# A change to a kernel

A Trainium2 kernel in raw Bass. Each change is traced through the code before it is run; then its result is given, and at the end why.

## The inputs

From the reference program:

~~~python
kernel_name = 'mk_audio_tower_d1_tok_audfeat256_r4_e2b839'
~~~

The reference program's inputs, by name, type and shape:

~~~text
x: float32 [64, 1, 10240]
L0_tok_conv0_w: float32 [128, 1, 10]
L0_tok_conv0_b: float32 [128]
L0_tok_conv1_w: float32 [128, 128, 8]
L0_tok_conv1_b: float32 [128]
L0_tok_conv2_w: float32 [128, 128, 4]
L0_tok_conv2_b: float32 [128]
L0_tok_conv3_w: float32 [128, 128, 4]
L0_tok_conv3_b: float32 [128]
L0_tok_n0_w: float32 [128]
L0_tok_n0_b: float32 [128]
L0_tok_n1_w: float32 [128]
L0_tok_n1_b: float32 [128]
L0_tok_n2_w: float32 [128]
L0_tok_n2_b: float32 [128]
L0_tok_n3_w: float32 [128]
L0_tok_n3_b: float32 [128]
L0_tok_n4_w: float32 [128]
L0_tok_n4_b: float32 [128]
L0_tok_mlp_w1: float32 [128, 512]
L0_tok_mlp_b1: float32 [512]
L0_tok_mlp_w2: float32 [512, 512]
L0_tok_mlp_b2: float32 [512]
L0_tok_mlp_w3: float32 [512, 1]
L0_tok_mlp_b3: float32 [1]
L0_attn_Wq: float32 [64, 64]
L0_attn_bq: float32 [64]
L0_attn_Wk: float32 [64, 64]
L0_attn_bk: float32 [64]
L0_attn_Wv: float32 [64, 64]
L0_attn_bv: float32 [64]
L0_ffn_route_id: int32 [64]
L0_ffn_Wi: float32 [128, 64]
L0_ffn_bi: float32 [128]
L0_ffn_Wr: float32 [2, 16, 128, 128]
L0_ffn_br: float32 [2, 16, 128]
L0_ffn_Ws: float32 [2, 1, 128, 128]
L0_ffn_bs: float32 [2, 1, 128]
L0_ffn_Wo: float32 [64, 128]
L0_ffn_bo: float32 [64]
~~~

## The kernel

This version passes the check below. Parts that the changes do not touch are left out, as marked.

~~~python
from contextlib import ExitStack
import concourse.bass as bass
from concourse import mybir
F32 = mybir.dt.float32
F32R = mybir.dt.float32r
BF16 = mybir.dt.bfloat16
I32 = mybir.dt.int32
ALU = mybir.AluOpType
ACT = mybir.ActivationFunctionType
AX = mybir.AxisListType
P = 128
B = 64
L = 10240
EPS = 1e-5
TEMP = 1e-5
T0, T1, T2, T3 = 2048, 512, 256, 128
K0, STR0 = 10, 5
LPAD = L + 6
GS = 4
NG = B // GS
HALF = T0 // 2
XW = STR0 * (HALF - 1) + K0 + 0
NTAP = K0 + 1
# ... lines 24 to 34 left out
EW = P + 1
D = 64
CB, CG, CN = 0, 3, 6
CG4, CN4, CM1, CM2, CW3, CBQ, CBK, CBI = 9, 10, 11, 15, 19, 23, 24, 25
NCOLS = 26
FAR = 1e30
W = 4
# ... lines 42 to 53 left out
FULL = conv_tiles(LOOP_FROM)
FULLN = norm_tiles(LOOP_FROM)
def before(g, tiles, full_from):
# ... lines 57 to 67 left out
def waits_behind(eng, sem, count, *others):
    others = [(s, c if isinstance(c, int) else eng.compute_val(c)) for s, c in others]
    eng.wait_ge(sem, count)
    for s, c in others:
        until(eng, s, c)
def each_iteration(eng, step, before_last=None):
# ... lines 74 to 82 left out
CHUNKS = 4
CH = HALF // CHUNKS
# ... lines 85 to 103 left out
def has(g, what):
    if not isinstance(g, int):
        return True
    return {"conv1": g < NG, "conv2": 0 <= g - 1 < NG, "conv3": 0 <= g - 2 < NG, "next": g + 1 < NG,
            "batch": 0 <= g - 1 and g <= LAST}[what]
def tiles_of(g, tiles, full):
    return tiles(g) if isinstance(g, int) else full
def audio_kernel(nc, a, out):
    with ExitStack() as ctx:
        F = ctx.enter_context(nc.sbuf_tensor("F", [P, B * T3], F32))
# ... lines 114 to 126 stand in the diff
    with ExitStack() as ctx:
        def sb(name, shape, dt=F32, at=None):
            return (at or ctx).enter_context(nc.sbuf_tensor(name, shape, dt))
        def sem(name):
            return outer.enter_context(nc.semaphore(name))
        convs = ctx.enter_context(ExitStack())
# ... lines 133 to 158 left out
            S = sb("S", [P, SR, 3, CH], BF16, st)
# ... lines 160 to 168 left out
        with ExitStack() as cv:
# ... lines 170 to 176 left out
            N = sb("N", [P, NRING, T1], F32, cv)
            AF = sb("AF", [P, NRING, T1], F32, cv)
        scratch = nc.dram_tensor("scratch", (ROWS, B * T0), BF16, kind="Internal").ap()
# ... lines 180 to 190 left out
        turned = sem("turned")
# ... lines 192 to 233 left out
        block = ctx.enter_context(nc.Block())
        @block.sync
        def _(sp):
            sp.dma_start(wraw[:, :, :], a["wconv"]).then_inc(w_in, 16)
            x = a["xpad"]
            halves = bass.AP(x.tensor, x.offset, [(LPAD, B), (STR0 * HALF, 2), (1, XW)])
            sp.dma_start(xs[:, :], halves).then_inc(x_in, 16)
            sp.wait_ge(tg_clear, 1)
            sp.wait_ge(gram_act, 1)
            for t in range(0, BLK, 2):
                sp.dma_start(TG[STR0 * t:STR0 * t + K0, t, :], Gs[0:K0, :]).then_inc(tg_in, 16)
            bias_row = Gs[K0:K0 + 1, :].unsqueeze(1).broadcast_to([1, BLK, NTAP])
            sp.dma_start(TG[BW:BW + 1, :, :], bias_row).then_inc(tg_in, 16)
            sp.wait_ge(ones_set, 2)
            for i in range(3 * NTAP, ROWS):
                sp.dma_start(scratch[i, :].rearrange("(p t) -> p t", p=P), ones_bf[:, :]).then_inc(ones_out, 16)
            for m in range(CHUNKS * NTAP):
                c, k = divmod(m, NTAP)
                sp.wait_ge(low_ready, m + 1)
                dst = scratch[k:3 * NTAP:NTAP, :].rearrange("i (p c t) -> c p i t", p=P, c=CHUNKS)[c]
                sp.dma_start(dst, S[:, m % SR, :, :]).then_inc(rows_out[m % SR], 16)
            sp.wait_ge(ones_out, 16 * (ROWS - 3 * NTAP))
            for i in range(SR):
                sp.wait_ge(rows_out[i], 16 * len(range(i, CHUNKS * NTAP, SR)))
            def load(clip, slot):
                for q in range(3):
                    src = scratch[:, bass.ds(clip * T0, T0)]
                    sp.dma_start(R[ROWS * q:ROWS * (q + 1), slot, :], src).then_inc(r_in[slot], 16)
            for s in range(4):
                load(s, s)
            with sp.Fori(0, NG - 1) as i:
                for s in range(4):
                    sp.wait_ge(conv0_done, i * 16 + (4 * s + 4))
                    load(i * 4 + (4 + s), s)
            sp.wait_ge(conv0_done, B * 4)
            for dst, name in ((raw1, "mlp1"), (raw2, "mlp2")):
                sp.dma_start(dst, a[name]).then_inc(mlp_in, 16)
        @block.gpsimd
        def _(pool):
            pool.wait_ge(x_in, 16)
            W = STEP_T * STR0
            def stage(i):
                for d in range(2):
                    waits_behind(pool, x_in, 16, (turned, i * 2 + (d - 1)))
                    nc.gpsimd.tensor_copy(xst[:, d, 0:W + 5], xs[:, bass.ds(i * (2 * W) + d * W, W + 5)]).then_inc(staged, 1)
# ... lines 279 to 284 left out
            def borders0(clip, slot):
                waits_behind(pool, x_in, 16, (h0_low, clip * 4 + 4), (conv1_done, clip - 1))
# ... lines 287 to 290 left out
            def square(g, par, n, tile):
# ... lines 292 to 296 left out
                nc.gpsimd.tensor_tensor(sqf[:, :], y, y, ALU.mult).then_inc(sq_done, 1)
# ... lines 298 to 311 left out
            def step(g, par):
                tiles = tiles_of(g, conv_tiles, FULL)
                norms = tiles_of(g, norm_tiles, FULLN)
                if has(g, "conv1"):
                    for s in range(3):
                        borders0(g * 4 + (s + 1), (s + 1) % 2)
                        square(g, par, s, tiles[s])
                first = 3 if has(g, "conv1") else 0
                squares = [lambda n=n: square(g, par, n, tiles[n]) for n in range(first, len(tiles))]
                edges = [lambda n=n: borders(g, n, norms[n]) for n in range(len(norms))]
                for f in edges[:2]:
                    f()
                if has(g, "conv1"):
                    order = edges[2:4] + squares[:1] + edges[4:]
                    if has(g, "next"):
                        order += [lambda: borders0(g * 4 + 4, 0)]
                    order += squares[1:]
                else:
                    order = edges[2:] + squares
                for work in order:
                    work()
            each_iteration(pool, step)
        @block.scalar
        def _(act):
# ... lines 336 to 355 left out
            def roots(c):
                act.wait_ge(inv_ready, c + 1)
                part = slice(c * CH, (c + 1) * CH)
# ... lines 359 to 371 left out
            def centre(g, par, n, tile):
# ... lines 373 to 375 left out
                src = CONV[bank_of(tile)]
# ... lines 377 to 380 left out
                bias = bc[:, level - 1:level]
# ... lines 382 to 384 left out
            def relu(g, par, n, tile):
# ... lines 386 to 389 left out
                src = N[:, slot, :]
                if level == 3:
                    dst = F[:, bass.ds((g - 3) * (GS * T3), GS * T3)]
                elif level == 1:
                    src = src.rearrange("p (q r) -> p r q", r=2)
                    dst = AF[:, slot, :].rearrange("p (r q) -> p r q", r=2)
                else:
                    src = src.rearrange("p (s q r) -> p r s q", r=2, s=2)
                    dst = AF[:, slot, :].rearrange("p (r s q) -> p r s q", r=2, s=2)
                if level != 3:
                    until(act, al_done, splits_before(g) + max(n - NRING + 1, 0))
                nc.scalar.activation(dst, src, ACT.Relu, scale=cols[:, CG + level - 1:CG + level],
                                     bias=cols[:, CN + level - 1:CN + level]).then_inc(relu_done, 1)
# ... lines 403 to 405 left out
            def step(g, par):
                tiles = tiles_of(g, conv_tiles, FULL)
                norms = tiles_of(g, norm_tiles, FULLN)
                conv1 = has(g, "conv1")
                if conv1:
                    for s in range(2):
                        for r in range(4):
                            relu0(g * 4 + (s + 1), (s + 1) % 2, r)
                        centre(g, par, s, tiles[s])
                if has(g, "batch"):
                    act.wait_ge(iv_done, g * 4)
                    until(act, parts_done, g * 5 - 8)
                    nc.scalar.activation(rs[:, :], iv[:, :], ACT.Sqrt).then_inc(rs_done, 1)
                if conv1:
                    for r in range(4):
                        relu0(g * 4 + 3, 1, r)
                    centre(g, par, 2, tiles[2])
                relus = [lambda n=n: relu(g, par, n, norms[n]) for n in range(len(norms))]
                centres = [lambda n=n: centre(g, par, n, tiles[n]) for n in range(3 if conv1 else 0, len(tiles))]
                ahead = [lambda r=r: relu0(g * 4 + 4, 0, r) for r in range(4)] if conv1 and has(g, "next") else []
                if conv1:
                    order = relus[:4] + centres[:1] + ahead[:1] + relus[4:5] + ahead[1:2] + relus[5:6] + centres[1:2] \
                        + relus[6:] + ahead[2:] + centres[2:]
                else:
                    order = relus + centres
                for work in order:
                    work()
            each_iteration(act, step)
        @block.vector
        def _(dve):
# ... lines 436 to 495 left out
            def inverse(c):
                part = slice(c * CH, (c + 1) * CH)
# ... lines 498 to 524 left out
            def split(g, par, n, tile):
# ... lines 526 to 531 left out
                if level == 1:
                    src = AF[:, slot, :].rearrange("p (r q) -> p r q", r=2)
                    hi, lo = (A1[:, part, :, s, 1:T2 + 1] for part in range(2))
                    until(dve, conv2_done, (g - 1) * 2)
                else:
                    src = AF[:, slot, :].rearrange("p (r s q) -> p r s q", r=2, s=2)
# ... lines 538 to 544 left out
            def step(g, par):
# ... lines 546 to 601 left out
        def _(pe):
            pe.wait_ge(c0_in, 16)
            pe.wait_ge(ones_set, 1)
            nc.tensor.matmul(bank[4][:, 0:NTAP], onesC[:, :], c0[:, :], start=True, stop=True).then_inc(gram_steps, 1)
            pe.wait_ge(gram_steps, 2)
            nc.tensor.matmul(bank[5][0:NTAP, 0:NTAP], c0c[:, :], c0c[:, :], start=True, stop=True).then_inc(gram_steps, 1)
# ... lines 608 to 611 left out
            def turn(i, d):
                waits_behind(pe, const_in, 80, (staged, i * 2 + (d + 1)), (xt0_ready, i * 2 + (d - 1)))
# ... lines 614 to 616 left out
                mm.then_inc(turned, 1)
# ... lines 618 to 660 left out
            def conv_small(g, level, s, fill):
# ... lines 662 to 664 left out
                first, buf, w = (8, A1, T2) if level == 2 else (12, A2, T3)
                dst = CONV[bank_of(tile)]
# ... lines 667 to 705 left out
            def step(g, par):
# ... lines 707 to 756 left out
            each_iteration(pe, step)
MLP_ORDER = ((2, 0), (1, 0), (1, 1), (2, 1), (1, 2), (1, 3), (2, 2), (2, 3))
PASSES = ((0, 0), (0, 1), (1, 0))
def mlp_order(i):
    return [t for t in MLP_ORDER if t[0] == 2 or not isinstance(i, int) or i + 1 < NG]
def mlp_before(i):
    return i * 8 + KC
def mlp_steps(eng, step):
    step(0, 0)
    step(1, 1)
    with eng.Fori(1, NG // 2 - 1) as i:
        for d in range(2):
# ... lines 769 to 775 stand in the diff
        def sb(name, shape, dt=F32):
            return ctx.enter_context(nc.sbuf_tensor(name, shape, dt))
        def sem(name):
            return outer.enter_context(nc.semaphore(name))
# ... lines 780 to 784 left out
        Lrow = sb("Lrow", [2, B * T3])
        mlp_setup = sem("mlp_setup")
        f_high = sem("f_high")
        f_low = sem("f_low")
        z_sums = sem("z_sums")
        z_gelu = sem("z_gelu")
        z_high = sem("z_high")
# ... lines 792 to 805 stand in the diff
                act.wait_ge(z_sums, n + 1)
                until(act, z_low, n - 3)
                b = CM1 + m if layer == 1 else CM2 + m
                nc.scalar.activation(Z[:, at, :], bank[at][:, :], ACT.Gelu, bias=cols[:, b:b + 1]).then_inc(z_gelu, 1)
            def logits(i, par):
                act.wait_ge(logit_sums, i * KC + KC)
                nc.scalar.activation(Lrow[:, bass.ds(i * DM, DM)], bank[4 + par][0:2, :], ACT.Copy).then_inc(logit_rows, 1)
            for m in range(KC):
                gelu(m, m, 1, m)
# ... lines 815 to 820 stand in the diff
            logits(NG - 1, (NG - 1) % 2)
        @block.vector
        def _(dve):
            def split_f(i, par):
                nc.vector.tensor_copy(Fp[:, par, 0, :], F[:, bass.ds(i * DM, DM)]).then_inc(f_high, 1)
                dve.wait_ge(f_high, i + 1)
                nc.vector.tensor_tensor(Fp[:, par, 1, :], F[:, bass.ds(i * DM, DM)], Fp[:, par, 0, :].bitcast(F32),
                                        ALU.subtract).then_inc(f_low, 1)
            def split_z(n, at, hi, lo):
# ... lines 830 to 832 left out
                nc.vector.tensor_tensor(lo, Z[:, at, :], hi.bitcast(F32), ALU.subtract).then_inc(z_low, 1)
# ... lines 834 to 836 left out
            nc.vector.tensor_tensor(W2[:, 1], raw2, W2[:, 0].bitcast(F32), ALU.subtract).then_inc(mlp_setup, 1)
# ... lines 838 to 840 left out
            def step(i, par):
                for j, (layer, m) in enumerate(mlp_order(i)):
                    n = mlp_before(i) + j
                    if layer == 1:
                        split_z(n, j % KC, Z1[:, 1 - par, 0, m, :], Z1[:, 1 - par, 1, m, :])
# ... lines 846 to 851 stand in the diff
        @block.tensor
        def _(pe):
            def chunk(n, at, layer, m, par):
                until(pe, z_gelu, n - 3)
                k = 0
                depth = 1 if layer == 1 else KC
                for kc in range(depth):
                    for w, x in PASSES:
# ... lines 860 to 863 left out
                        mm = nc.tensor.matmul(bank[at][:, :], lhs, rhs, start=(k == 0), stop=(k == 3 * depth - 1))
# ... lines 865 to 878 left out
            def step(i, par):
                order = mlp_order(i)
                for j, (layer, m) in enumerate(order):
                    n = mlp_before(i) + j
                    if j == 0:
                        pe.wait_ge(z_low, KC if isinstance(i, int) and i == 0 else i * 8 + 2)
                    if (layer, m) == (1, 0):
                        pe.wait_ge(f_low, i + 2)
                    chunk(n, j % KC, layer, m, par if layer == 2 else 1 - par)
                    if j == 0 and not (isinstance(i, int) and i == 0):
# ... lines 889 to 906 stand in the diff
        wi = sb("wi", [P, P])
# ... lines 908 to 925 stand in the diff
        sd = sb("sd", [P, W, 3, 3, GS])
        Xn = sb("Xn", [P, W, 2, P])
        H0 = sb("H0", [P, W, GS, D])
        Xc = sb("Xc", [P, W, 2, GS, D])
        Xa = sb("Xa", [P, W, 2, GS, D])
# ... lines 931 to 935 left out
        psum_ = sb("prob_sums", [P, W, 2, GS])
        PT = sb("PT", [P, W, GS, P])
        H1 = sb("H1", [P, W, GS, D])
        H1b = sb("H1b", [P, W, GS, D])
# ... lines 940 to 954 stand in the diff
        stats = [sem(f"stats{i}") for i in range(3)]
        moments = [sem(f"moments{i}") for i in range(3)]
        var_eps = [sem(f"var_eps{i}") for i in range(3)]
        root = [sem(f"root{i}") for i in range(3)]
# ... lines 959 to 978 left out
        h1_ready = sem("h1_ready")
# ... lines 980 to 982 left out
        experts_in = [sem(f"experts_in{h}") for h in range(W)]
        out_done = sem("out_done")
        o_ready = sem("o_ready")
        stored = [sem(f"stored{h}") for h in range(W)]
# ... lines 987 to 993 stand in the diff
        def each_round(eng, steps, behind_first=None):
            one = rounds(steps)
            one(0, ("attention",))
            if behind_first:
                behind_first()
            with eng.Fori(1, ROUNDS) as k:
                one(k, ("attention", "experts"))
            one(ROUNDS, ("experts",))
        def att(h):
            return bank[h]
        def exp(h):
            return bank[W + h]
# ... lines 1006 to 1013 stand in the diff
                sp.dma_start(dst, a[name]).then_inc(tail_in, 16)
            sp.wait_ge(experts_sum, 3)
            def fetch(k, h):
                sp.wait_ge(hidden_ready[2], k * W + (h + 1))
                for c in range(GS):
                    e = sp.value_load(route[0:1, bass.ds(k * (W * GS) + (h * GS + c), 1)], min_val=0, max_val=NE - 1)
                    for l in range(2):
                        sp.dma_start(GW[:, h, c, l, :], wx[:, l, bass.ds(e, 1), :].rearrange("p o w -> p (o w)"))\
                            .then_inc(experts_in[h], 16)
            with sp.Fori(0, NG // W) as k:
                for h in range(W):
                    fetch(k, h)
                for h in range(W):
                    sp.wait_ge(o_ready, k * W + (h + 1))
                    dst = out[bass.ds(k * (W * GS) + h * GS, GS)].rearrange("b c d -> c b d")
                    sp.dma_start(dst, O[:, h]).then_inc(stored[h], 16)
            for h in range(W):
# ... lines 1031 to 1078 stand in the diff
                    .then_inc(ft_ready, 1)
            def root_of(norm, n):
                def f(q, h):
                    act.wait_ge(var_eps[norm], q + 1)
                    nc.scalar.activation(sd[:, h, norm, 1, 0:n], sd[:, h, norm, 0, 0:n], ACT.Sqrt).then_inc(root[norm], 1)
                return f
            def first(q, h):
                act.wait_ge(norm_turned[0], q + 1)
                nc.scalar.activation(H0[:, h].rearrange("p b n -> p (b n)"), att(h)[:, 0:GS * D], ACT.Relu,
                                     scale=cols[:, CG4:CG4 + 1], bias=cols[:, CN4:CN4 + 1]).then_inc(h0_ready, 1)
            def turned(i):
                def f(q, h):
                    act.wait_ge(norm_turned[1 + i], q + 1)
                    nc.scalar.activation(XT[:, h, i].rearrange("p a c -> p (a c)"), (att, exp)[i](h)[:, 0:2 * P], ACT.Copy)\
                        .then_inc(xt_ready[i], 1)
                return f
            def queries_keys(q, h):
                act.wait_ge(qk_done, q + 1)
                for i, b in ((0, CBQ), (1, CBK)):
                    nc.scalar.activation(QK[:, h, i].rearrange("p a c -> p (a c)"), att(h)[:, i * 2 * P:(i + 1) * 2 * P],
                                         ACT.Identity, bias=cols[:, b:b + 1]).then_inc(qk_ready, 1)
            def probs(q, h):
                act.wait_ge(shift_ready, q + 1)
                for c in range(GS):
                    nc.scalar.activation(PR[:, h, c, :], att(h)[:, c * P:(c + 1) * P], ACT.Exp, scale=D ** -0.5,
                                         bias=mx[:, h, 1, c:c + 1], accum_out=psum_[:, h, 0, c:c + 1])\
# ... lines 1105 to 1109 left out
            def hidden0(q, h):
                act.wait_ge(hidden_done[0], q + 1)
                nc.scalar.activation(HF[:, h, 0].rearrange("p b c -> p (b c)"), exp(h)[:, :], ACT.Relu,
                                     bias=cols[:, CBI:CBI + 1]).then_inc(hidden_ready[0], 1)
            def hidden(l):
                def f(q, h):
                    act.wait_ge(hidden_done[1 + l], q + 1)
                    for c in range(GS):
                        clip = (c % 2) * 2 + c // 2
                        ins = nc.scalar.activation(HF[:, h, 1 + l, c, :], exp(h)[:, c * P:(c + 1) * P], ACT.Relu,
                                                   bias=GW[:, h, clip, l, P:EW])
# ... lines 1121 to 1143 stand in the diff
                    for j in range(n):
                        nc.vector.bn_stats(st[:, h, norm, j, :], src(h, j)).then_inc(stats[norm], 1)
                def aggr(q, h):
                    waits_behind(dve, tail_in, 128, (stats[norm], q * n + n))
                    for j in range(n):
                        nc.vector.bn_aggr(mv[:, h, norm, j, :], st[:, h, norm, j, :]).then_inc(moments[norm], 1)
                def eps(q, h):
                    dve.wait_ge(moments[norm], q * n + n)
                    nc.vector.tensor_scalar(sd[:, h, norm, 0, 0:n], mv[:, h, norm, 0:n, 1], unbias, EPS, ALU.mult, ALU.add)\
                        .then_inc(var_eps[norm], 1)
                def inv(q, h):
                    dve.wait_ge(root[norm], q + 1)
                    nc.vector.reciprocal(sd[:, h, norm, 2, 0:n], sd[:, h, norm, 1, 0:n]).then_inc(invroot[norm], 1)
                return [stat, aggr, eps, inv]
            def norm_pooled(q, h):
                dve.wait_ge(invroot[0], q + 1)
                for j in range(2):
                    nc.vector.tensor_scalar(Xn[:, h, j, :], att(h)[:, j * P:(j + 1) * P], mv[:, h, 0, j, 0:1],
                                            sd[:, h, 0, 2, j:j + 1], ALU.subtract, ALU.mult).then_inc(normed[0], 1)
            def layer_norm(i, src):
                def centre(q, h):
                    nc.vector.tensor_tensor(Xc[:, h, i], src(h), mv[:, h, 1 + i, :, 0:1].broadcast_to([P, GS, D]),
                                            ALU.subtract).then_inc(centred[i], 1)
# ... lines 1167 to 1173 left out
            def values(q, h):
                dve.wait_ge(qkv_done, q + 1)
                nc.vector.tensor_tensor(Vt[:, h], att(h)[:, 0:2 * P].rearrange("p (a c) -> p a c", a=2),
                                        bv[:, :].unsqueeze(1).broadcast_to([P, 2, P]), ALU.add).then_inc(v_ready, 1)
# ... lines 1178 to 1181 left out
            def shift(q, h):
                dve.wait_ge(max_done, q + 1)
                nc.vector.tensor_scalar(mx[:, h, 1, :], mx[:, h, 0, :], -D ** -0.5, None, ALU.mult).then_inc(shift_ready, 1)
            def inv_sums(q, h):
                dve.wait_ge(probs_ready, q * GS + GS)
                nc.vector.reciprocal(psum_[:, h, 1, :], psum_[:, h, 0, :]).then_inc(inv_sum, 1)
            def residual(q, h):
# ... lines 1189 to 1193 left out
                ins.then_inc(h1_ready, 1)
            def with_bias(q, h):
                dve.wait_ge(h1_ready, q + (1 + W))
                nc.vector.tensor_tensor(H1b[:, h], H1[:, h], bo[:, :].unsqueeze(1).broadcast_to([P, GS, D]), ALU.add)\
                    .then_inc(h1b_ready, 1)
            def outputs(q, h):
# ... lines 1200 to 1202 left out
                nc.vector.tensor_tensor(O[:, h].rearrange("p b d -> p (b d)"), exp(h)[:, 0:GS * D],
                                        H1b[:, h].rearrange("p b d -> p (b d)"), ALU.add).then_inc(o_ready, 1)
            def sum_experts():
                dve.wait_ge(tail_in, 128)
                for l in range(2):
                    nc.vector.tensor_tensor(wx[:, l], wx[:, l], wsh[:, l, :].unsqueeze(1).broadcast_to([P, NE, EW]), ALU.add)\
# ... lines 1209 to 1211 left out
                nc.vector.tensor_tensor(mats, mats, ident[:, :].unsqueeze(1).broadcast_to([P, 2 * NE, P]), ALU.add)\
                    .then_inc(experts_sum, 1)
            n0 = moments_of(0, 2, lambda h, j: att(h)[:, j * P:(j + 1) * P], pooled, P / (P - 1))
            n1 = moments_of(1, GS, lambda h, j: H0[:, h, j, :], h0_ready, 1.0)
            n2 = moments_of(2, GS, lambda h, j: H1[:, h, j, :], h1_ready, 1.0)
# ... lines 1217 to 1232 stand in the diff
                for c in range(GS):
                    mm = nc.tensor.transpose(att(h)[:, c * P:(c + 1) * P], Fs[:, h, c, :], ident[:, :])
                mm.then_inc(f_turned, 1)
            def pool_time(q, h):
                pe.wait_ge(ft_ready, q + 1)
                pe.wait_ge(wm_ready, q + 1)
                for c in range(GS):
                    pair, one = divmod(c, 2)
                    mm = nc.tensor.matmul(att(h)[one * D:(one + 1) * D, pair * P:(pair + 1) * P], WM[:, h, c, :],
                                          FT[:, h, c, :], start=True, stop=True)
                mm.then_inc(pooled, 1)
            def turn_pooled(q, h):
# ... lines 1245 to 1248 left out
            def turn_normed(i):
                def f(q, h):
                    pe.wait_ge(normed[1 + i], q + 1)
                    for j in range(2):
                        src = Xa[:, h, i, 2 * j:2 * j + 2, :].rearrange("p b d -> p (b d)")
                        mm = nc.tensor.transpose((att, exp)[i](h)[:, j * P:(j + 1) * P], src, ident[:, :])
                    mm.then_inc(norm_turned[1 + i], 1)
                return f
# ... lines 1257 to 1269 left out
            def scores(one):
                def f(q, h):
                    if one == 0:
                        pe.wait_ge(v_ready, q + 1)
                    else:
                        pe.wait_ge(half_scores, q + 1)
                    r = slice(one * D, (one + 1) * D)
                    for pair in range(2):
                        c = 2 * pair + one
                        mm = nc.tensor.matmul(att(h)[:, c * P:(c + 1) * P], QK[r, h, 0, pair, :], QK[r, h, 1, pair, :],
                                              start=True, stop=True)
                    mm.then_inc((half_scores, scores_done)[one], 1)
                return f
            def turn_probs(q, h):
# ... lines 1284 to 1287 left out
            def attend(q, h):
# ... lines 1289 to 1295 left out
            def hidden0(one):
                def f(q, h):
                    if one == 0:
                        pe.wait_ge(xt_ready[1], q + 1)
                    else:
                        pe.wait_ge(half_hidden, q + 1)
                    r = slice(one * D, (one + 1) * D)
                    nc.tensor.matmul(exp(h)[:, one * 2 * P:(one + 1) * 2 * P], wi[r, :],
                                     XT[r, h, 1].rearrange("p a c -> p (a c)"), start=True, stop=True)\
                        .then_inc((half_hidden, hidden_done[0])[one], 1)
                return f
            def hidden(l):
                def f(q, h):
                    pe.wait_ge(hidden_ready[l], q + 1)
                    if l == 0:
                        fetched(q, h)
                    for c in range(GS):
                        clip = (c % 2) * 2 + c // 2
                        mm = nc.tensor.matmul(exp(h)[:, c * P:(c + 1) * P], GW[:, h, clip, l, 0:P],
                                              HF[:, h, l, c, :], start=True, stop=True)
                    mm.then_inc(hidden_done[1 + l], 1)
                return f
            def outputs(q, h):
                pe.wait_ge(hidden_ready[2], q + (1 + W))
                for c in range(GS):
                    clip = (c % 2) * 2 + c // 2
                    mm = nc.tensor.matmul(exp(h)[:, clip * D:(clip + 1) * D], HF[:, h, 2, c, :], wo[:, :], start=True,
                                          stop=True)
                mm.then_inc(out_done, 1)
# ... lines 1325 to 1333 stand in the diff
def bank_of(tile):
    return 2 if tile[0] == 3 else tile[1] % 2
def left_before(g, n):
    bank = bank_of(tiles_of(g, conv_tiles, FULL)[n])
    for back in range(4):
        tiles = FULL if not isinstance(g, int) else conv_tiles(g - back) if g >= back else []
        for m in reversed(range(n if back == 0 else len(tiles))):
            if bank_of(tiles[m]) == bank:
                return convs_before(g - back) + (m + 1)
    return 0
def late(g):
    return [t for t in tiles_of(g, conv_tiles, FULL) if t[0] != 1] if not isinstance(g, int) or g >= 0 else []
# ... lines 1346 to 1355 left out
def patches(xs, i, d):
    w = STEP_T * STR0
    first = xs[:, bass.ds(i * (2 * w) + d * w, w + STR0)]
    return bass.AP(first.tensor, first.offset, [(XW, P), (STR0, STEP_T), (1, K0)])
def kernel(**x):
# ... lines 1361 to 1367 left out
    rows = np.zeros((K0ROWS, 2, P), f)
    kind = np.zeros((K0ROWS, 4), f)
    for q in range(3):
        for part in range(3):
# ... lines 1372 to 1382 left out
    two = lambda v: np.concatenate([v, v])
# ... lines 1384 to 1397 left out
    arrays.update({
        "mlp1": x["tok_mlp_w1"], "mlp2": x["tok_mlp_w2"].reshape(KC, P, DM).transpose(1, 0, 2),
        "b3": np.repeat(x["tok_mlp_b3"][:, None], B, 0),
        "iota": np.tile(np.append(np.arange(D), FAR).astype(f), (P, 1)),
# ... lines 1402 to 1415 left out
~~~

## The check

Each version is built for the chip and then run in the instruction-level simulator with its race detector on. The run must end, and the outputs must be finite and agree with the reference within bounds. A version can fail by a data race, a semaphore race, a deadlock, NaN or inf, wrong values, a read of memory that it has not written, or a refusal by the build. The simulator fills memory that was never written with NaN and refuses most reads of bytes that still belong to an earlier tile. The race detector takes semaphore waits and drains, with what follows from them, as order. Queue order serves between TensorE's matmuls and transposes, except in the row-tile case below; on another engine it does not order a compute instruction's write after an earlier compute instruction's read, whatever the distance. It also counts as data races, when nothing orders them, two engines on one PSUM bank and 32-partition quadrant, reads included; two matmuls from different row tiles of one tiling mode into one bank and quadrant; and two Pool instructions in which different Q7 cores both read or both write the same 16 partitions, the cores being counted from each operand's start partition. A wait on an engine's compute instruction covers its earlier compute instructions. Most reads of SBUF or PSUM bytes last written under another tensor's name are refused, padding included.

## Change 1, to the kernel above

~~~diff
--- before.py
+++ after.py
@@ -114,13 +114,20 @@
         cols = ctx.enter_context(nc.sbuf_tensor("cols", [P, NCOLS], F32))
         ident = ctx.enter_context(nc.sbuf_tensor("ident", [P, P], F32))
         LG = ctx.enter_context(nc.sbuf_tensor("LG", [B, 2, T3], F32))
+        b3 = ctx.enter_context(nc.sbuf_tensor("b3", [B, 1], F32))
+        iota = ctx.enter_context(nc.sbuf_tensor("iota", [P, D + 1], F32))
+        csT = ctx.enter_context(nc.sbuf_tensor("csT", [P, B, 2], F32))
+        WM = ctx.enter_context(nc.sbuf_tensor("WM", [P, W, GS, D], F32))
+        wm_ready = ctx.enter_context(nc.semaphore("wm_ready"))
+        halves = [Half(nc, ctx, i) for i in range(2)]
+        shared = (LG, b3, iota, csT, WM, wm_ready, halves)
         bank = [ctx.enter_context(nc.psum_tensor(f"bank{i}", [P, 512], F32)) for i in range(8)]
         with ExitStack() as mlp:
             weights = [mlp.enter_context(nc.sbuf_tensor(*x)) for x in
                        (("R", [P, 4, T0], BF16), ("W1", [P, 2, DM], F32R), ("W3", [P, KC, P], F32R))]
             convolutions(nc, a, ctx, bank, F, cols, ident, weights)
-            importance_mlp(nc, ctx, bank, F, cols, LG, weights)
-        pool_attend_experts(nc, a, ctx, bank, F, cols, ident, LG, out)
+            importance_mlp(nc, a, ctx, bank, F, cols, ident, shared, weights)
+        pool_attend_experts(nc, a, ctx, bank, F, cols, ident, shared, out)
 def convolutions(nc, a, outer, bank, F, cols, ident, mlp_weights):
     R, W1, W3 = mlp_weights
     raw1, raw2 = raw_weights(R)
@@ -769,7 +776,72 @@
             step(i * 2 + d, d)
     step(NG - 2, 0)
     step(NG - 1, 1)
-def importance_mlp(nc, outer, bank, F, cols, LG, weights):
+class Half:
+    def __init__(self, nc, ctx, i):
+        self.rows = slice(i * B // 2, (i + 1) * B // 2)
+        self.logits_in, self.steps, self.turned, self.ready = (
+            ctx.enter_context(nc.semaphore(f"{name}{i}")) for name in ("logits_in", "imp_steps", "cs_turned", "csT_ready"))
+def importance_buffers(sb, i):
+    return [sb(f"{name}{i}", [B, width]) for name, width in
+            (("imp", T3), ("impn", T3), ("isum", 2), ("ones", T3), ("cs", T3 + 1))]
+def importance_prepare(nc, half, buffers):
+    imp, impn, isum, ones, cs = buffers
+    nc.gpsimd.memset(ones[half.rows, :], 1.0).then_inc(half.steps, 1)
+    nc.gpsimd.memset(cs[half.rows, 0:1], 0.0).then_inc(half.steps, 1)
+def importance_add(nc, dve, half, buffers, LG):
+    imp, impn, isum, ones, cs = buffers
+    r = half.rows
+    dve.wait_ge(half.logits_in, 32)
+    nc.vector.tensor_tensor(impn[r, :], LG[r, 0, :], LG[r, 1, :], ALU.add).then_inc(half.steps, 1)
+def importance_sigmoid(nc, act, half, buffers, b3):
+    imp, impn, isum, ones, cs = buffers
+    act.wait_ge(half.steps, 3)
+    nc.scalar.activation(imp[half.rows, :], impn[half.rows, :], ACT.Sigmoid, bias=b3[half.rows, :])\
+        .then_inc(half.steps, 1)
+def importance_cumulate(nc, dve, half, buffers):
+    imp, impn, isum, ones, cs = buffers
+    r = half.rows
+    dve.wait_ge(half.steps, 4)
+    nc.vector.tensor_scalar(impn[r, :], imp[r, :], TEMP, None, ALU.add).then_inc(half.steps, 1)
+    dve.wait_ge(half.steps, 5)
+    nc.vector.tensor_reduce(isum[r, 0:1], impn[r, :], AX.X, ALU.add).then_inc(half.steps, 1)
+    dve.wait_ge(half.steps, 6)
+    nc.vector.reciprocal(isum[r, 1:2], isum[r, 0:1]).then_inc(half.steps, 1)
+    dve.wait_ge(half.steps, 7)
+    nc.vector.tensor_scalar(imp[r, :], impn[r, :], isum[r, 1:2], float(D), ALU.mult, ALU.mult).then_inc(half.steps, 1)
+    dve.wait_ge(half.steps, 8)
+    nc.vector.tensor_tensor_scan(cs[r, 1:T3 + 1], ones[r, :], imp[r, :], 0.0, ALU.mult, ALU.add).then_inc(half.steps, 1)
+def importance_turn(nc, pe, half, buffers, ident, banks):
+    imp, impn, isum, ones, cs = buffers
+    r = half.rows
+    pe.wait_ge(half.steps, 9)
+    for s in range(2):
+        nc.tensor.transpose(banks[s][:, 0:B // 2], cs[r, 1 - s:1 - s + T3], ident[r, r]).then_inc(half.turned, 1)
+def importance_out(nc, act, half, csT, banks):
+    act.wait_ge(half.turned, 2)
+    for s in range(2):
+        nc.scalar.activation(csT[:, half.rows, s], banks[s][:, 0:B // 2], ACT.Copy).then_inc(half.ready, 1)
+def pooling_weights(nc, pool, half, shared, E, steps, before, q, h, free=None):
+    LG, b3, iota, csT, WM, wm_ready, halves = shared
+    E1, E2, E3 = E
+    c = csT[:, bass.ds(q * GS, GS), :].rearrange("p b s -> p (b s)")
+    shape = [P, 2 * GS, D + 1]
+    nc.gpsimd.tensor_tensor(E1[:, :, :], c.unsqueeze(2).broadcast_to(shape),
+                            iota[:, :].unsqueeze(1).broadcast_to(shape), ALU.subtract).then_inc(steps, 1)
+    waits_behind(pool, half.ready, 2, (steps, before + 1))
+    nc.gpsimd.tensor_scalar(E2[:, :, :], E1[:, :, :], FAR, 0.0, ALU.min, ALU.max).then_inc(steps, 1)
+    pool.wait_ge(steps, before + 2)
+    nc.gpsimd.tensor_tensor(E3[:, :, :, :].rearrange("p b s n -> p (b s) n"), E2[:, :, 0:D], E2[:, :, 1:D + 1],
+                            ALU.subtract).then_inc(steps, 1)
+    pool.wait_ge(steps, before + 3)
+    if free:
+        free()
+    nc.gpsimd.tensor_tensor(WM[:, h], E3[:, :, 0, :], E3[:, :, 1, :], ALU.subtract).then_inc(wm_ready, 1)
+def pooling_buffers(sb, i):
+    return [sb(f"{name}{i}", [P, *shape]) for name, shape in
+            (("cs_less_n", (2 * GS, D + 1)), ("above", (2 * GS, D + 1)), ("steps_between", (GS, 2, D)))]
+def importance_mlp(nc, a, outer, bank, F, cols, ident, shared, weights):
+    LG, b3, iota, csT, WM, wm_ready, halves = shared
     R, W1, W3 = weights
     raw1, raw2 = raw_weights(R)
     with ExitStack() as ctx:
@@ -792,14 +864,27 @@
         z_low = sem("z_low")
         logit_sums = sem("logit_sums")
         logit_rows = sem("logit_rows")
-        logits_in = sem("logits_in")
+        imp_in = sem("imp_in")
+        wm_steps = sem("wm_steps_mlp")
+        half, buffers, E = halves[0], importance_buffers(sb, 0), pooling_buffers(sb, 0)
         block = ctx.enter_context(nc.Block())
         @block.sync
         def _(sp):
-            sp.wait_ge(logit_rows, NG)
-            for r in range(2):
-                sp.dma_start(LG[:, r, :], Lrow[r:r + 1, :].rearrange("p (b t) -> p b t", b=B)).then_inc(logits_in, 16)
-            sp.wait_ge(logits_in, 32)
+            for dst, name in ((b3[:, :], "b3"), (iota[:, :], "iota")):
+                sp.dma_start(dst, a[name]).then_inc(imp_in, 16)
+            for i, hf in enumerate(halves):
+                sp.wait_ge(logit_rows, (i + 1) * NG // 2)
+                for r in range(2):
+                    src = Lrow[r:r + 1, i * B // 2 * T3:(i + 1) * B // 2 * T3].rearrange("p (b t) -> p b t", t=T3)
+                    sp.dma_start(LG[hf.rows, r, :], src).then_inc(hf.logits_in, 16)
+            sp.wait_ge(halves[1].logits_in, 32)
+        @block.gpsimd
+        def _(pool):
+            importance_prepare(nc, half, buffers)
+            pool.wait_ge(imp_in, 32)
+            pool.wait_ge(half.ready, 2)
+            for q in range(W):
+                pooling_weights(nc, pool, half, shared, E, wm_steps, q * 3, q, q)
         @block.scalar
         def _(act):
             def gelu(n, at, layer, m):
@@ -815,6 +900,11 @@
             def step(i, par):
                 for j, (layer, m) in enumerate(mlp_order(i)):
                     gelu(mlp_before(i) + j, j % KC, layer, m)
+                    if isinstance(i, int) and (i, j) == (NG - 2, 3):
+                        act.wait_ge(imp_in, 32)
+                        importance_sigmoid(nc, act, half, buffers, b3)
+                    if isinstance(i, int) and (i, j) == (NG - 1, 1):
+                        importance_out(nc, act, half, csT, bank[6:8])
                     if j == 1 and not (isinstance(i, int) and i == 0):
                         logits(i - 1, 1 - par)
             mlp_steps(act, step)
@@ -846,6 +936,10 @@
                     else:
                         until(dve, logit_sums, i * KC + (m - 3))
                         split_z(n, j % KC, Z2[:, 0, m, :], Z2[:, 1, m, :])
+                    if isinstance(i, int) and (i, j) == (NG - 2, 1):
+                        importance_add(nc, dve, half, buffers, LG)
+                    if isinstance(i, int) and (i, j) == (NG - 2, 6):
+                        importance_cumulate(nc, dve, half, buffers)
                 if not isinstance(i, int) or i + 2 < NG:
                     split_f(i + 2, par)
             mlp_steps(dve, step)
@@ -889,18 +983,20 @@
                         logits(i - 1, 1 - par, 3)
                     elif layer == 2 and m > 0:
                         logits(i, par, m - 1)
+                    if isinstance(i, int) and (i, j) == (NG - 1, 0):
+                        importance_turn(nc, pe, half, buffers, ident, bank[6:8])
             mlp_steps(pe, step)
             logits(NG - 1, (NG - 1) % 2, 3)
-def pool_attend_experts(nc, a, outer, bank, F, cols, ident, LG, out):
+def pool_attend_experts(nc, a, outer, bank, F, cols, ident, shared, out):
     with ExitStack() as ctx:
         def sb(name, shape, dt=F32):
             return ctx.enter_context(nc.sbuf_tensor(name, shape, dt))
         def sem(name):
             return outer.enter_context(nc.semaphore(name))
+        LG, b3, iota, csT, WM, wm_ready, halves = shared
+        half, buffers, E = halves[1], importance_buffers(sb, 1), pooling_buffers(sb, 1)
         ROUNDS = NG // W
         route = sb("route", [1, B], I32)
-        b3 = sb("b3", [B, 1])
-        iota = sb("iota", [P, D + 1])
         wattn = sb("wattn", [P, 3, P])
         bv = sb("bv", [P, P])
         bo = sb("bo", [P, D])
@@ -908,18 +1004,8 @@
         wo = sb("wo", [P, D])
         wx = sb("wx", [P, 2, NE, EW])
         wsh = sb("wsh", [P, 2, EW])
-        imp = sb("imp", [B, T3])
-        impn = sb("impn", [B, T3])
-        isum = sb("isum", [B, 2])
-        ones = sb("ones", [B, T3])
-        cs = sb("cs", [B, T3 + 1])
-        csT = sb("csT", [P, B, 2])
         Fs = sb("Fs", [P, W, GS, T3])
         zero = sb("zero", [P, 2 * GS])
-        E1 = sb("E1", [P, 2 * GS, D + 1])
-        E2 = sb("E2", [P, 2 * GS, D + 1])
-        E3 = sb("E3", [P, GS, 2, D])
-        WM = sb("WM", [P, W, GS, D])
         FT = sb("FT", [P, W, GS, P])
         st = sb("st", [P, W, 3, GS, 6])
         mv = sb("mv", [P, W, 3, GS, 2])
@@ -940,15 +1026,10 @@
         GW = sb("GW", [P, W, GS, 2, EW])
         HF = sb("HF", [P, W, 3, GS, P])
         O = sb("O", [P, W, GS, D])
-        imp_in = sem("imp_in")
         tail_in = sem("tail_in")
         experts_sum = sem("experts_sum")
-        imp_steps = sem("imp_steps")
-        cs_turned = sem("cs_turned")
-        csT_ready = sem("csT_ready")
         f_staged = sem("f_staged")
         wm_steps = sem("wm_steps")
-        wm_ready = sem("wm_ready")
         f_turned = sem("f_turned")
         ft_ready = sem("ft_ready")
         pooled = sem("pooled")
@@ -987,7 +1068,9 @@
         def rounds(steps):
             def one(k, parts):
                 for part, step in steps:
-                    if part in parts:
+                    if part == "once" and isinstance(k, int) and k == 0:
+                        step()
+                    elif part in parts:
                         for h in range(W):
                             step((k if part == "attention" else k - 1) * W + h, h)
             return one
@@ -1006,8 +1089,6 @@
         block = ctx.enter_context(nc.Block())
         @block.sync
         def _(sp):
-            for dst, name in ((b3[:, :], "b3"), (iota[:, :], "iota")):
-                sp.dma_start(dst, a[name]).then_inc(imp_in, 16)
             for dst, name in ((wattn[:, :, :], "attn"), (bv[:, :], "bv"),
                               (bo[:, :], "bo"), (wi[:, :], "wi"), (wo[:, :], "wo"), (wx[:, :, :, :], "wr"),
                               (wsh[:, :, :], "ws"), (route[:, :], "route")):
@@ -1031,48 +1112,32 @@
                 sp.wait_ge(stored[h], (ROUNDS + 1) * 16)
         @block.gpsimd
         def _(pool):
-            nc.gpsimd.memset(ones[:, :], 1.0).then_inc(imp_steps, 1)
-            nc.gpsimd.memset(cs[:, 0:1], 0.0).then_inc(imp_steps, 1)
-            nc.gpsimd.memset(E3[:, :, :, :], 0.0).then_inc(h1_ready, W)
+            importance_prepare(nc, half, buffers)
+            nc.gpsimd.memset(H0[:, :, 0, 0:1], 0.0).then_inc(h1_ready, W)
             for h in range(W):
                 nc.gpsimd.memset(O[:, h, 0, 0:1], 0.0).then_inc(stored[h], 16)
             nc.gpsimd.memset(Fs[:, :, 0, 0:1], 0.0).then_inc(f_turned, W)
-            nc.gpsimd.memset(WM[:, :, 0, 0:1], 0.0).then_inc(pooled, W)
+            nc.gpsimd.memset(FT[:, :, 0, 0:1], 0.0).then_inc(pooled, W)
             nc.gpsimd.memset(HF[:, :, 0, 0, 0:1], 0.0).then_inc(hidden_ready[2], W)
             nc.gpsimd.memset(zero[:, :], 0.0).then_inc(wm_steps, 1)
-            pool.wait_ge(csT_ready, 2)
             pool.wait_ge(wm_steps, 1)
-            pool.wait_ge(imp_in, 32)
             def stage(q, h):
                 pool.wait_ge(f_turned, q + 1)
                 src = F[:, bass.ds(q * DM, DM)].rearrange("p (b t) -> p b t", b=GS)
                 nc.gpsimd.tensor_tensor(Fs[:, h], src, zero[:, 0:GS].unsqueeze(2).broadcast_to([P, GS, T3]), ALU.add)\
                     .then_inc(f_staged, 1)
             def weights(q, h):
-                c = csT[:, bass.ds(q * GS, GS), :].rearrange("p b s -> p (b s)")
-                shape = [P, 2 * GS, D + 1]
-                nc.gpsimd.tensor_tensor(E1[:, :, :], c.unsqueeze(2).broadcast_to(shape),
-                                        iota[:, :].unsqueeze(1).broadcast_to(shape), ALU.subtract).then_inc(wm_steps, 1)
-                waits_behind(pool, csT_ready, 2, (wm_steps, q * 3 + 2))
-                nc.gpsimd.tensor_scalar(E2[:, :, :], E1[:, :, :], 0.0, None, ALU.max).then_inc(wm_steps, 1)
-                pool.wait_ge(wm_steps, q * 3 + 3)
-                nc.gpsimd.tensor_tensor(E3[:, :, :, :].rearrange("p b s n -> p (b s) n"), E2[:, :, 0:D], E2[:, :, 1:D + 1],
-                                        ALU.subtract).then_inc(wm_steps, 1)
-                pool.wait_ge(wm_steps, q * 3 + 4)
-                pool.wait_ge(pooled, q + 1)
-                nc.gpsimd.tensor_tensor(WM[:, h], E3[:, :, 0, :], E3[:, :, 1, :], ALU.subtract).then_inc(wm_ready, 1)
-            with pool.Fori(0, ROUNDS) as k:
+                pooling_weights(nc, pool, half, shared, E, wm_steps, q * 3 + (1 - 3 * W), q, h,
+                                lambda: pool.wait_ge(pooled, q + 1))
+            for h in range(W):
+                stage(h, h)
+            pool.wait_ge(half.ready, 2)
+            with pool.Fori(1, ROUNDS) as k:
                 for step in (stage, weights):
                     for h in range(W):
                         step(k * W + h, h)
         @block.scalar
         def _(act):
-            act.wait_ge(imp_steps, 3)
-            act.wait_ge(imp_in, 32)
-            nc.scalar.activation(imp[:, :], impn[:, :], ACT.Sigmoid, bias=b3[:, :]).then_inc(imp_steps, 1)
-            act.wait_ge(cs_turned, 2)
-            for s in range(2):
-                nc.scalar.activation(csT[:, :, s], bank[s][:, 0:B], ACT.Copy).then_inc(csT_ready, 1)
             def features(q, h):
                 act.wait_ge(f_turned, q + (1 + W))
                 nc.scalar.activation(FT[:, h], att(h)[:, :].rearrange("p (b c) -> p b c", b=GS), ACT.Copy)\
@@ -1121,23 +1186,14 @@
                     ins.then_inc(hidden_ready[1 + l], 1)
                 return f
             A, E = "attention", "experts"
-            each_round(act, [(A, features), (A, root_of(0, 2)), (E, root_of(2, GS)), (A, first), (E, turned(1)),
+            each_round(act, [(A, features), (A, root_of(0, 2)),
+                             ("once", lambda: importance_sigmoid(nc, act, half, buffers, b3)),
+                             (E, root_of(2, GS)), (A, first),
+                             ("once", lambda: importance_out(nc, act, half, csT, bank[6:8])), (E, turned(1)),
                              (A, root_of(1, GS)), (E, hidden0), (A, turned(0)), (A, queries_keys), (E, hidden(0)),
                              (E, hidden(1)), (A, probs), (A, probs_t)])
         @block.vector
         def _(dve):
-            nc.vector.tensor_tensor(impn[:, :], LG[:, 0, :], LG[:, 1, :], ALU.add).then_inc(imp_steps, 1)
-            dve.wait_ge(imp_steps, 4)
-            nc.vector.tensor_scalar(impn[:, :], imp[:, :], TEMP, None, ALU.add).then_inc(imp_steps, 1)
-            dve.wait_ge(imp_steps, 5)
-            nc.vector.tensor_reduce(isum[:, 0:1], impn[:, :], AX.X, ALU.add).then_inc(imp_steps, 1)
-            dve.wait_ge(imp_steps, 6)
-            nc.vector.reciprocal(isum[:, 1:2], isum[:, 0:1]).then_inc(imp_steps, 1)
-            dve.wait_ge(imp_steps, 7)
-            nc.vector.tensor_scalar(imp[:, :], impn[:, :], isum[:, 1:2], float(D), ALU.mult, ALU.mult).then_inc(imp_steps, 1)
-            dve.wait_ge(imp_steps, 8)
-            nc.vector.tensor_tensor_scan(cs[:, 1:T3 + 1], ones[:, :], imp[:, :], 0.0, ALU.mult, ALU.add)\
-                .then_inc(imp_steps, 1)
             def moments_of(norm, n, src, ready, unbias):
                 def stat(q, h):
                     dve.wait_ge(ready, q + (1 if norm == 1 else 1 + W))
@@ -1217,16 +1273,14 @@
             c1, s1 = layer_norm(0, lambda h: H0[:, h])
             c2, s2 = layer_norm(1, lambda h: H1[:, h])
             A, E = "attention", "experts"
-            each_round(dve, [(E, n2[0]), (A, n0[0]), (E, n2[1]), (A, n0[1]), (A, n0[2]), (E, n2[2]), (A, n0[3]), (A, norm_pooled),
+            each_round(dve, [(E, n2[0]), (A, n0[0]),
+                             ("once", lambda: importance_add(nc, dve, half, buffers, LG)), (E, n2[1]), (A, n0[1]), (A, n0[2]), (E, n2[2]), (A, n0[3]), (A, norm_pooled),
+                             ("once", lambda: importance_cumulate(nc, dve, half, buffers)),
                              (E, c2), (E, n2[3]), (E, s2), (A, n1[0]), (A, n1[1]), (A, n1[2]), (A, c1), (A, n1[3]), (A, s1),
                              (E, with_bias), (A, values), (A, maxima), (A, shift), (E, outputs), (A, inv_sums),
                              (A, residual)], sum_experts)
         @block.tensor
         def _(pe):
-            pe.wait_ge(imp_steps, 9)
-            for s in range(2):
-                nc.tensor.transpose(bank[s][:, 0:B], cs[:, 1 - s:1 - s + T3], ident[0:B, 0:B]).then_inc(cs_turned, 1)
-            pe.wait_ge(csT_ready, 2)
             def turn_features(q, h):
                 pe.wait_ge(h1_ready, q + 1)
                 pe.wait_ge(f_staged, q + 1)
@@ -1325,9 +1379,12 @@
             def fetched(q, h):
                 pe.wait_ge(experts_in[h], (q + -h) * (2 * GS * 16 // W) + 2 * GS * 16)
             A, E = "attention", "experts"
-            each_round(pe, [(A, turn_features), (A, pool_time), (A, turn_pooled), (E, turn_normed(1)), (E, hidden0(0)),
+            each_round(pe, [(A, turn_features), (A, pool_time), (A, turn_pooled),
+                            ("once", lambda: importance_turn(nc, pe, half, buffers, ident, bank[6:8])),
+                            (E, turn_normed(1)), (E, hidden0(0)),
                             (E, hidden0(1)), (A, turn_normed(0)), (A, queries_keys), (E, hidden(0)), (A, values),
-                            (A, scores(0)), (A, scores(1)), (E, hidden(1)), (E, outputs), (A, turn_probs), (A, attend)])
+                            (A, scores(0)), (A, scores(1)), (E, hidden(1)), (E, outputs), (A, turn_probs), (A, attend)],
+                       lambda: pe.wait_ge(half.ready, 2))
 def raw_weights(R):
     flat = R[:, :, :].bitcast(F32).rearrange("p s t -> p (s t)")
     return flat[:, 0:DM], flat[:, DM:DM + KC * DM].rearrange("p (k n) -> p k n", k=KC)
~~~

### Trace

1. The diff, hunk by hunk.
- `audio_kernel`: `b3`, `iota`, `csT`, `WM`, `wm_ready` and two `Half` objects move to the outer context.
- New helpers: each half has rows 0:32 or 32:64 and the semaphores `logits_in`, `steps`, `turned`, `ready`. `pooling_weights` now uses `min FAR, max 0`.
- MLP block, SP and Pool: loads `b3` and `iota`, writes `LG` by halves, computes `WM[:, 0..3]`.
- MLP ACT, DVE, PE: half 0's importance chain at steps 14 and 15, through `bank[6:8]`.
- Tail: old buffers and semaphores removed; half 1's buffers are allocated.
- `rounds`: the `"once"` steps run at k = 0.
- Tail Pool: seed memsets move to `H0` and `FT`; the loop starts at 1.
- Tail ACT, DVE, PE: half 1's chain inside round 0, with `bank[6:8]`; PE waits `half.ready` after round 0.

2. Constants: NG = 16, W = 4, ROUNDS = 4. `mlp_before(i) = i * 8 + KC` and `MLP_ORDER` give KC = 4. Steps 0, 1, 14 and 15 are Python ints. `mlp_order(15)` has four entries, so (15, 0) and (15, 1) exist, as do (14, 1), (14, 3) and (14, 6).

3. Half 0 counts on `steps`: two memsets give 2, the add 3, the sigmoid 4, the five DVE operations 5 to 9, and PE waits 9. The sigmoid waits 3, which needs all three increments. The add overwrites no earlier access. `tensor_scalar(impn...)` rewrites what the sigmoid read, behind `wait_ge(half.steps, 4)`. The final write to `imp` follows waits 5 to 7. Every count has one possible source set.

4. `LG` half 0: SP waits `logit_rows` 8, meaning `logits(0..7)` are done. With DM = GS·T3 = 512 that is columns 0..4095, exactly `0:32*128`. The second half waits 16 and reads 4096:8192. Each `logits_in` carries two DMAs and is waited at 32.

5. Is there a cycle in the MLP? The sigmoid at ACT (14, 3) needs DVE (14, 1), which needs only gelu n = 117 and DMAs from step 8. Cumulate at DVE (14, 6) needs ACT (14, 3). PE's turn at (15, 0) needs cumulate, which needs gelu 122 and PE chunk 122. ACT's out at (15, 1) needs the turn. Each dependency points backwards in step order, so no cycle forms.

6. PSUM in the MLP: chunks use `bank[at]` with at in 0..3, logits use `bank[4 + par]`, so banks 6 and 7 are free. PE writes them, ACT waits `turned` 2 and reads. Both transposes of half 0 use row tile 0, each into its own bank. The shape is [32,128] in, [128,32] out, with `ident[0:32, 0:32]`. For half 1 both operands start at partition 32 and the output at 0, matching the tile-position rule in the Trainium skill, "TensorE: Matmul & The Clock Gate".

7. Pool in the MLP: `wm_steps_mlp` starts at 0 and `before = q * 3`. For q = 0 the waits are 1, 2, 3; for q = 3 they are 10, 11, 12. Is the rewrite of `E1` at q+1 ordered after its read at q? The wait `before + 2` covers that read. `E2` is rewritten after `before + 3`. `E3` at q+1 is written after waits on later Pool instructions, which cover the earlier `WM` instruction that read it. q = 0..3 reads `csT` clips 0..15, inside half 0, behind `half.ready` 2. `min(x, 1e30)` leaves the values as before, since `cs - iota` never exceeds about 64. `wm_ready` ends at 4, which `pool_time` waits as q + 1 in round 0.

8. Pool memsets on sliced rows. The Trainium skill, "GPSIMD Engine Reference", warns that consecutive Pool instructions are no barrier between cores. For half 1, `importance_prepare` writes `ones[32:64]` and `cs[32:64, 0:1]` with no wait after them. Counted from the start partition, as the check counts, core 0 writes partitions 32-47 and core 1 writes 48-63. The two memsets agree with each other. The next line is `nc.gpsimd.memset(H0[:, :, 0, 0:1], 0.0)`, starting at partition 0, so partitions 32-47 are written by core 2 and 48-63 by core 3. Is anything between them? The following instructions are the memsets of `O`, `Fs`, `FT`, `HF` and `zero`, and the first Pool wait is `pool.wait_ge(wm_steps, 1)` after all of them. The check names "two Pool instructions in which different Q7 cores both read or both write the same 16 partitions" as a race, with no condition that the bytes coincide. In the old code `ones[:, :]` started at 0, so the cores agreed. For half 0 the start is 0 and the cores agree as well. In the tail, cores 0 and 2 both write partitions 32-47 with no order: a data race under that rule.

9. Tail seeds. `H0` memset against ACT `first`: PE `turn_features` waits `h1_ready` q + 1, seeded with 4 by this memset, and the chain to `norm_turned[0]` carries the order. `FT` memset against ACT `features`: it waits `f_turned` q + 5, which includes the seed from the `Fs` memset. That memset precedes the `FT` memset, so its increment does not cover it. The other path is `f_staged`: Pool waits `wm_steps` 1 on the `zero` memset, which covers `FT`, then stages. PE waits `f_staged`, then increments `f_turned`. The same path orders the `pooled` seed before PE's increments.

10. Tail `wm_steps`: 1 after `zero`. For q = 4, `before = 12 - 11 = 1`, waits 2, 3, 4. For q = 15, `before = 34`, waits 35 to 37, and the total is 1 + 36 = 37. `free` waits `pooled` q + 1 = 5, the seed plus `pool_time(0)`, which read `WM[:, 0]`. `wm_ready` continues 5..16. Pool waits half 1's `ready` before the loop, so clips 32..63 are written. Python binds Pool's `E` when its function is traced, and the later `E = "experts"` is local to the other functions.

11. Half 1 in round 0. The add waits `logits_in` 32, already met. ACT's sigmoid follows `root_of(0, 2)` and needs the add, which follows `n0[0]`. Cumulate follows `norm_pooled`, PE's turn follows `turn_pooled`, ACT's out follows `first`. DVE `n1[0]` comes after cumulate, so no cycle. `b3` was waited by ACT in the MLP block. Banks 6 and 7 are `exp(2)` and `exp(3)`, unused in round 0, and PE waits `half.ready` 2 before round 1 writes them. Their earlier use by half 0 lies across the block boundary. Pool's wait on `ready` blocks only round 1's staging.

12. DVE operands of half 1 all start at partition 32: `LG`, `ones`, `imp`, `isum`, so the inputs share a quadrant. Space: the MLP and convolution phases gain about 5 KiB from the outer tensors, and the MLP about 8 KiB more. The lines that size the remaining buffers are left out, so the total cannot be formed.

13. Weighing. Counts, banks and values close in steps 3 to 7 and 9 to 11. The open item is step 8: memsets at partitions 32:64 followed at once by full-height memsets, with different Q7 cores on the same 16 partitions, on every schedule. A space refusal would come earlier but rests on unseen sizes. The forecast is a data race at the start of the tail's Pool program.

Verdict before the run: it fails with a data race (chance of passing: 20 in 100).

### Result

The version failed with a data race.

~~~text
RaceCondition: Serialization hazard (Pool instruction with Q7 core 0 writing SBUF partitions 32-47 then Pool instruction with Q7 core 2 writing SBUF partitions 32-47): the earlier instruction is Pool instruction #774 and engine Pool is only synchronized with Pool instructions through #772 when the current instruction issues; two Q7 cores both reading, or both writing, the same 16 SBUF partitions at the same time can corrupt data and hang the Pool engine (seen on trn2 hardware). Make the Pool engine wait for the earlier instruction's completion before it issues the current one.
Earlier instruction:
I-6978 :  PL Memset out=[dt.float32@cs1_set+4128:[[129, 32], [1, 1]]] mode=Const constant=0  update:S[imp_steps1]++1
Current instruction:
I-6979 :  PL Memset out=[dt.float32@H0_set:[[1024, 128], [256, 4]]] mode=Const constant=0  update:S[h1_ready]+=4
~~~

## Trying a fix

Step 8 found it: Pool #774, the `cs1` memset from partition 32, puts core 0 on partitions 32-47, and the `H0` memset puts core 2 there, with Pool synchronized only through #772. A tail wait for `half.steps` 2 must separate them; half 0 starts at 0.

~~~diff
--- before.py
+++ after.py
@@ -1114,4 +1114,5 @@
         def _(pool):
             importance_prepare(nc, half, buffers)
+            pool.wait_ge(half.steps, 2)
             nc.gpsimd.memset(H0[:, :, 0, 0:1], 0.0).then_inc(h1_ready, W)
             for h in range(W):
~~~

Count 2 needs both sliced memsets complete before any full-height memset issues. The third increment, DVE's add, follows `n0[0]`, whose wait on `pooled` needs PE, and PE needs `f_staged` from Pool after this wait; so it cannot stand in for a memset, and no cycle forms. No space is added. What remains is a second fault later in the tail, hidden because the run stopped at its start; the counts and banks printed there appear to close. Chance of passing: 86 in 100.

The patched version passed the check.

The run confirms that waiting for `half.steps` 2 cures the fault; the patched version was not run on a chip. It gives up only the overlap of the two sliced memsets with the next ones. "must separate them" is too strong: a wait is needed only while the sliced writes stay on Pool and nothing else orders them before the full-height ones. The `ones` memset is covered too; no other printed Pool operand starts above partition 0. The change's hunks passed together, not singly.

## Why change 1 failed

The deciding rule comes from the check: Q7 cores are counted from each operand's start partition, and two different cores that both write the same 16 partitions need order, even in different tensors. In the passing kernel these memsets were `ones[:, :]` and `cs[:, 0:1]`, starting like their neighbours at partition 0, so every 16 partitions kept one core. The message reports that the hazard was seen on trn2 hardware.

The trace in hindsight. Step 8 decided it. Step 12 rested on left-out sizes; the build accepted the kernel, which settles the space doubt. Step 11 leaned on the block boundary for banks 6 and 7; the patched version keeps that use and passed. Its "blocks only round 1's staging" is too narrow: the wait stands before Pool's loop, so it also holds back round 1's weights and all that follows. The trace named no second fault, and the run showed none.

To carry over. When a change slices a Pool instruction's operand to start at a partition other than 0, compare it with every Pool instruction that no wait orders against it, counting Q7 cores from each start partition. Two reads of the same 16 partitions by different cores, or two writes, need a wait or an explicit drain between them even when the tensors differ.
